# Shared-expert tiles: loads and stores moved to SP's queue, evacuation of the shared output moved to ScalarE, second bias seeded through the third sum, routing tail and pad stores rescheduled

A Trainium2 kernel in raw Bass, reviewed for correctness before it was run.

## The reference

~~~python
import numpy as np
import jax
import jax.numpy as jnp
def _softmax(x, axis=-1):
    return jax.nn.softmax(x, axis=axis)
def _gelu(x):
    return jax.nn.gelu(x, approximate=True)
def _silu(x):
    return jax.nn.silu(x)
def _sigmoid(x):
    return jax.nn.sigmoid(x)
def _layernorm(x, axis=-1, eps=1e-05):
    m = jnp.mean(x, axis=axis, keepdims=True)
    v = jnp.var(x, axis=axis, keepdims=True)
    return (x - m) / jnp.sqrt(v + eps)
def _scatter_add(tgt, idx, src, axis=0):
    return tgt.at[idx].add(src)
def _segment_sum(src, seg, n):
    return jax.ops.segment_sum(src, seg, n)
kernel_name = 'mk_seq_postln_d1_jaxref_r8_d91f28'
def setup_inputs(seed: int=0):
    np.random.seed(seed)
    _w = jnp.asarray
    def _L0_attn_setup():
        import jax, jax.numpy as jnp
        import numpy as np
        HIDDEN = 256
        HEADS = 16
        HEAD_DIM = HIDDEN // HEADS
        NEG = -10000000000.0
        key = jax.random.key(seed)
        k1, k2, k3 = jax.random.split(key, 3)
        x = jax.random.normal(k1, (2, 256, HIDDEN), dtype=jnp.float32)
        w_qkv = jax.random.normal(k2, (HIDDEN, 3 * HIDDEN), dtype=jnp.float32) / np.sqrt(HIDDEN)
        w_out = jax.random.normal(k3, (HIDDEN, HIDDEN), dtype=jnp.float32) / np.sqrt(HIDDEN)
        return {'x': x, 'w_qkv': w_qkv, 'w_out': w_out}
    _L0_attn_in = _L0_attn_setup()
    def _L0_ffn_setup():
        import jax, jax.numpy as jnp
        import numpy as np
        E = 16
        D = 256
        H = 176
        HS = 2 * 176
        TOP_K = 6
        ROUTE_SCALE = 1.0
        key = jax.random.key(seed)
        ks = jax.random.split(key, 16)
        s = 0.02
        return {'x': jax.random.normal(ks[0], (4, 128, D), dtype=jnp.float32), 'gate_w': jax.random.normal(ks[1], (E, D), dtype=jnp.float32) * s, 'gate_b': jax.random.normal(ks[2], (E,), dtype=jnp.float32) * s, 'w1': jax.random.normal(ks[3], (E, H, D), dtype=jnp.float32) * s, 'b1': jax.random.normal(ks[4], (E, H), dtype=jnp.float32) * s, 'w2': jax.random.normal(ks[5], (E, D, H), dtype=jnp.float32) * s, 'b2': jax.random.normal(ks[6], (E, D), dtype=jnp.float32) * s, 'w3': jax.random.normal(ks[7], (E, H, D), dtype=jnp.float32) * s, 'b3': jax.random.normal(ks[8], (E, H), dtype=jnp.float32) * s, 'ws1': jax.random.normal(ks[9], (HS, D), dtype=jnp.float32) * s, 'bs1': jax.random.normal(ks[10], (HS,), dtype=jnp.float32) * s, 'ws2': jax.random.normal(ks[11], (D, HS), dtype=jnp.float32) * s, 'bs2': jax.random.normal(ks[12], (D,), dtype=jnp.float32) * s, 'ws3': jax.random.normal(ks[13], (HS, D), dtype=jnp.float32) * s, 'bs3': jax.random.normal(ks[14], (HS,), dtype=jnp.float32) * s}
    _L0_ffn_in = _L0_ffn_setup()
    _d = {'L0_attn_x': _L0_attn_in['x'], 'L0_attn_w_qkv': _L0_attn_in['w_qkv'], 'L0_attn_w_out': _L0_attn_in['w_out'], 'L0_ffn_gate_w': _L0_ffn_in['gate_w'], 'L0_ffn_gate_b': _L0_ffn_in['gate_b'], 'L0_ffn_w1': _L0_ffn_in['w1'], 'L0_ffn_b1': _L0_ffn_in['b1'], 'L0_ffn_w2': _L0_ffn_in['w2'], 'L0_ffn_b2': _L0_ffn_in['b2'], 'L0_ffn_w3': _L0_ffn_in['w3'], 'L0_ffn_b3': _L0_ffn_in['b3'], 'L0_ffn_ws1': _L0_ffn_in['ws1'], 'L0_ffn_bs1': _L0_ffn_in['bs1'], 'L0_ffn_ws2': _L0_ffn_in['ws2'], 'L0_ffn_bs2': _L0_ffn_in['bs2'], 'L0_ffn_ws3': _L0_ffn_in['ws3'], 'L0_ffn_bs3': _L0_ffn_in['bs3']}
    _x0 = _d['L0_attn_x']
    _d['L0_attn_x'] = jax.random.normal(jax.random.fold_in(jax.random.key(seed), 1), (8, 512, 256), dtype=_x0.dtype)
    del _x0
    return _d
def reference(L0_attn_x, L0_attn_w_qkv, L0_attn_w_out, L0_ffn_gate_w, L0_ffn_gate_b, L0_ffn_w1, L0_ffn_b1, L0_ffn_w2, L0_ffn_b2, L0_ffn_w3, L0_ffn_b3, L0_ffn_ws1, L0_ffn_bs1, L0_ffn_ws2, L0_ffn_bs2, L0_ffn_ws3, L0_ffn_bs3):
    def _L0_attn_ref(x, w_qkv, w_out):
        import jax, jax.numpy as jnp
        import numpy as np
        HIDDEN = 256
        HEADS = 16
        HEAD_DIM = HIDDEN // HEADS
        NEG = -10000000000.0
        b, s, _ = x.shape
        qkv = x @ w_qkv
        qkv = qkv.reshape(b, s, 3, HEADS, HEAD_DIM)
        q, k, v = (qkv[:, :, 0], qkv[:, :, 1], qkv[:, :, 2])
        scale = jnp.sqrt(jnp.float32(HEAD_DIM)).astype(x.dtype)
        q = q / scale
        scores = jnp.einsum('bqhd,bkhd->bhqk', q, k)
        causal_mask = jnp.arange(s)[:, None] >= jnp.arange(s)[None, :]
        scores = jnp.where(causal_mask[None, None], scores, NEG)
        attn = jax.nn.softmax(scores, axis=-1)
        out = jnp.einsum('bhqk,bkhd->bqhd', attn, v).reshape(b, s, HIDDEN)
        return out @ w_out
    def _L0_ffn_ref(x, gate_w, gate_b, w1, b1, w2, b2, w3, b3, ws1, bs1, ws2, bs2, ws3, bs3):
        import jax, jax.numpy as jnp
        import numpy as np
        E = 16
        D = 256
        H = 176
        HS = 2 * 176
        TOP_K = 6
        ROUTE_SCALE = 1.0
        shape = x.shape
        xf = x.reshape(-1, shape[-1])
        scores = xf @ gate_w.T
        probs = jax.nn.softmax(scores.astype(jnp.float32), axis=-1)
        biased = probs + gate_b
        _, idx = jax.lax.top_k(biased, TOP_K)
        weights = jnp.take_along_axis(probs, idx, axis=1) * ROUTE_SCALE
        weights = weights.astype(x.dtype)
        onehot = jax.nn.one_hot(idx, E, dtype=weights.dtype)
        cw = jnp.einsum('tk,tke->te', weights, onehot)
        def expert_step(y, params):
            W1, B1, W2, B2, W3, B3, c = params
            h = jax.nn.silu(xf @ W1.T + B1) * (xf @ W3.T + B3)
            out = h @ W2.T + B2
            return (y + c[:, None] * out, None)
        y0 = jnp.zeros_like(xf)
        y, _ = jax.lax.scan(expert_step, y0, (w1, b1, w2, b2, w3, b3, cw.T))
        z = jax.nn.silu(xf @ ws1.T + bs1) * (xf @ ws3.T + bs3) @ ws2.T + bs2
        return (y + z).reshape(shape)
    x = L0_attn_x
    x = _layernorm(x + _L0_attn_ref(x, L0_attn_w_qkv, L0_attn_w_out), axis=-1)
    x = _layernorm(x + _L0_ffn_ref(x, L0_ffn_gate_w, L0_ffn_gate_b, L0_ffn_w1, L0_ffn_b1, L0_ffn_w2, L0_ffn_b2, L0_ffn_w3, L0_ffn_b3, L0_ffn_ws1, L0_ffn_bs1, L0_ffn_ws2, L0_ffn_bs2, L0_ffn_ws3, L0_ffn_bs3), axis=-1)
    return x
_drawn_inputs = setup_inputs
def setup_inputs(seed=0):
    import zlib
    import numpy as np
    out = dict(_drawn_inputs(seed))
    spreads = {}
    factors = {'L0_ffn_gate_w': 8.0,
     'L0_ffn_gate_b': 8.0,
     'L0_ffn_w1': 8.0,
     'L0_ffn_b1': 8.0,
     'L0_ffn_w2': 8.0,
     'L0_ffn_b2': 26.424,
     'L0_ffn_w3': 8.0,
     'L0_ffn_b3': 8.0,
     'L0_ffn_ws1': 2.863,
     'L0_ffn_bs1': 23.304,
     'L0_ffn_ws2': 2.816,
     'L0_ffn_bs2': 14.499,
     'L0_ffn_ws3': 2.832,
     'L0_ffn_bs3': 25.831}
    for name, (base, spread) in spreads.items():
        noise = np.random.default_rng([zlib.crc32(name.encode()), seed]).standard_normal(out[name].shape)
        drawn = base * np.exp(spread * noise) if base else spread * noise
        out[name] = jnp.asarray(drawn.astype(out[name].dtype))
    for name, factor in factors.items():
        out[name] = (out[name] * factor).astype(out[name].dtype)
    return out
~~~

## The kernel before

This version passed the check below.

Parts that the change does not touch are left out, as marked.

~~~python
from contextlib import ExitStack
import numpy as np
import concourse.bass as bass
from concourse import mybir
P = 128
B, S, D = 8, 512, 256
HEADS, HD = 16, 16
E, H, HS, TOP_K = 16, 176, 352, 6
KD = D // P
QT = S // P
GH = 4
NG = HEADS // GH
SUBS = 8
STACK = 6 * HD
SHIFT_ROWS = 3
Q_BLOCKS = (0, 0, 0, 1, 1, 2)
K_BLOCKS = (0, 1, 2, 0, 1, 0)
FILLS = 11
T_ALL = B * S
PAY = 276
ID_COL = D + E
CAP = T_ALL + P
UNUSED_ROW = E * CAP
PAD_RUNS = 16
BLOCKS = 207
UNROLL = 12
SUMS = 3
LAST_BLOCKS = BLOCKS % UNROLL
HR = H - P
PACK = 64
HB = 2 * P
UP, W2_AT = 2 * H, 4 * H
W_COLS = W2_AT + 2 * D
W_E = 2 * W_COLS
BIAS_ROWS = 96
ST = 3
HALF = 2
HT_TOK = HALF * P
HALVES = T_ALL // HT_TOK
HC1 = 10
DEEP = 3
PART_ROOM = 13
T1 = ST * HC1
T_SH = ST * HALVES
EPS = 1e-5
MASKED = -1e30
TAKEN = -3.0e38
TWO_ONES = float(np.array([0x3F803F80], np.uint32).view(np.float32)[0])
ABOVE_ALL = 3.3e38
PROB_FILLS = [(kt, (2 * pair + i,)) for kt in (0, 1) for pair in range(2) for i in range(2)] + [
    (kt, (2 * pair, 2 * pair + 1)) for kt in (2, 3) for pair in range(2)]
PROB_FILLS_OF_SUB = [(0, 1), (2, 3), (4, 5), (6, 7), (8,), (9,), (10,), (11,)]
SF = len(PROB_FILLS)
ST_BANKS, SM_BANKS = 2, 3
assert SF % ST_BANKS == 0
SCORE_FILLS = (
    [(3, (h,)) for h in range(4)] + [(2, (h,)) for h in range(4)] + [(1, (0, 1)), (1, (2, 3)), (0, (0, 1, 2, 3))]
)
FILLS_OF_SUB = [
# ... lines 60 to 64 left out
MISC = {
# ... lines 66 to 70 left out
REST_AT = {(0, 2): 0, (0, 3): 1, (0, 6): 2, (0, 7): 3}
PARTS_AT = {(0, 3): 0, (0, 4): 1, (0, 7): 2, (1, 0): 3}
SUM_AT = {(1, 4): 0, (1, 6): 1}
STATS_AT = {(1, 5): 0, (1, 6): 1}
INVERSE_AT = (1, 7)
NORMALIZE_AT = {(2, 1): 0, (2, 2): 1}
ROUTE_AT = {(3, 1): 0, (3, 2): 1, (3, 4): 2, (3, 5): 3, (3, 6): 4}
SOFTMAX_AT = (3, 2)
SHIFT_AT = {(0, 3): 0, (0, 5): 1, (1, 3): 0, (1, 4): 1, (2, 2): 0, (2, 3): 1, (3, 1): 0, (3, 3): 1}
SPLIT_X_AT, LOW_X_AT = (3, 1), (3, 3)
ATTEND_AT = {1: 1, 2: 2, 3: 3}
READ_AT, ROWS_AT, RECIP_AT, NORM_AT, ATTEND_FIRST_AT = 3, 5, 5, 6, 7
PE_ORDER = [
# ... lines 84 to 88 left out
MAXIMA_AHEAD = [
# ... lines 90 to 94 left out
PROBS_AHEAD = [
# ... lines 96 to 100 left out
NEXT_BATCH = ("q0", "k0", "q1", "k1", "v0", "v1")
QK = NEXT_BATCH[:4]
BATCH_BEFORE = ("t0", "t1", "p0", "p1", "x0", "x1", "r", "d")
K_BY_ACT = 1
PROLOGUE = ["q0", "k0", "q1", "k1", "v0", "v1", "m"]
EPILOGUE = list(BATCH_BEFORE)
WARM_UP, KEEP_WARM = 16, 8
WARM_FOR_STAGE, WARM_FOR_SCORES = 4, 1
SCATTERS_AT = {(0, 1): 1, (0, 4): 1, (0, 6): 1}
# ... lines 110 to 112 left out
SCATTERS_LAST = {(0, s): 1 for s in (1, 2, 3, 4, 5, 6)}
SCATTERS_LAST.update({(1, s): 1 for s in (0, 2, 3, 4, 5)})
SCATTERS_LAST.update({(2, s): 1 for s in (0, 1, 2, 3, 6, 7)})
SCATTERS_LAST.update({(3, 0): 1, (3, 1): 1, (3, 3): 1})
RANK_AT = (0, 0)
SPLIT_BIAS_AT = {(1 + n // 4, 2 * (n % 4)): n for n in range(8)}
ROWS_TILE = 1
FIRST_W_AT = {(0, 4): 0, (1, 0): 1, (1, 4): 2, (2, 0): 3, (2, 6): 4, (3, 2): 5}
EPILOGUE_AT = {2: ("t0", "t1"), 4: ("p0", "p1"), 7: ("x0", "x1"), 9: ("r",), 11: ("d",)}
NORMALIZE_TILE, SOFTMAX_TILE, STORE_X1_TILE, RANK_TILE = 6, 10, 9, 11
SCATTERS_UP_TO_INVERSE = 9
TABLE_TILES = (12, 13, 15)
PADS_FROM = 14
SCATTERS_FROM = 12
W_ITEMS = ST + E
W_ORDER = (0, 1, 14, 2, 3, 4, 5, 6, 7, 8, 9, 10, 11, 12, 13, 15)
W_ITEM_AT = {2: 6, 3: 7, 6: 8, 9: 9, 12: 10, 14: 11, 17: 12, 18: 13, 20: 14}
W_LOAD_AT = {13: 12, 15: 13, 17: 14}
W_FRONT, W_ON_SP = max(W_ITEM_AT.values()) + 1, min(W_LOAD_AT.values())
LATE_W = W_ITEMS - W_FRONT
LATE_TURNS, END_TURNS, PE_TURNS = 4, 1, 2
LATE_FROM = (0, 19, 28, 37)
LATE_W_AT = {LATE_FROM[m] + 4 + half: (m, half) for m in range(LATE_W) for half in range(2)}
LATE_LOAD_AT = {LATE_FROM[m] + half: (m, half) for m in range(LATE_W) for half in range(2)}
LATE_CHECK = 4
ON_PE = UNROLL * PE_TURNS
BIAS_LOADS = 16
BIAS_LOAD_AT = {n + 3: n for n in range(BIAS_LOADS)}
END_LOADS = BLOCKS - LAST_BLOCKS - END_TURNS * UNROLL
END_LOAD_AT = {END_LOADS + n: n for n in range(ST + 1)}
END_SPLIT_AT = {END_LOADS + 7 + 2 * i: i for i in range(ST)}
# ... lines 144 to 146 left out
AFTER_SCORES, AFTER_ATTEND, AFTER_ROUTER, AFTER_RANK, AFTER_TABLES, AFTER_SCATTER = 2, 5, 9, 12, 13, 15
FINAL_ORDER = (0, 1, 2, 3, 10, 4, 5, 11, 6, 7, 12, 8, 9, 13, 14, 15)
FINAL_FIRST = 2
FINAL_GROUPS = ((0, 4), (4, 8), (8, 12), (12, 14), (14, 16))
NORMALIZED_BEHIND = 6
FINAL_FROM, DVE_LOW_UP_TO = T1 + 6, T1 + 9
SPLIT_FIRST_X1_AT = (3, 4)
CLEARED, CONSTS = 11, 14
Y_PIECES = B - 1
Y_ROWS = P * -(-(T_ALL + P) // (P * Y_PIECES))
# ... lines 157 to 167 left out
MISC_FIRST = [k for k in MISC if has(0, k[0], MISC[k])]
# ... lines 169 to 177 left out
FILLS_BEFORE_EPILOGUE = (
# ... lines 179 to 183 left out
def postln_layer(nc, xT, x, wqk, wv, wo, gw, gb, ws, we, be, b13, b2s, out):
    fp32, f32r, bf16 = mybir.dt.float32, mybir.dt.float32r, mybir.dt.bfloat16
    i32, u32 = mybir.dt.int32, mybir.dt.uint32
    ALU, ACT, AX = mybir.AluOpType, mybir.ActivationFunctionType, mybir.AxisListType
# ... lines 188 to 190 left out
    def sem(name):
        return ctx.enter_context(nc.semaphore(name))
    def sb(name, shape, dt=fp32, where=ctx):
        return where.enter_context(nc.sbuf_tensor(name, shape, dt))
    def sa(name, shape, dt=fp32):
        return sb(name, shape, dt, phase_a)
    with ctx:
        x1_d = nc.dram_tensor("x1_d", (T_ALL + P, D), fp32).ap()
        z_d = nc.dram_tensor("z_d", (T_ALL + P, D), fp32).ap()
        y_d = nc.dram_tensor("y_d", (T_ALL + P, D), fp32).ap()
        x1T_d = nc.dram_tensor("x1T_d", (B, P, KD, S), fp32).ap()
        xs_d = nc.dram_tensor("xs_d", (E * CAP + P, PAY), fp32).ap()
        pads_d = nc.dram_tensor("pads_d", (P, PAY), fp32).ap()
# ... lines 204 to 226 left out
        XT = [sa(f"xT_{n}", [P, KD, S], f32r) for n in ("hi", "lo")]
        WQK = [sa(f"wqk_{n}", [P, KD, 4, P], f32r) for n in ("hi", "lo")]
        WV = [sa(f"wv_{n}", [P, KD, D], f32r) for n in ("hi", "lo")]
# ... lines 230 to 242 left out
        WO = [sa(f"wo_{n}", [P, KD, D], f32r) for n in ("hi", "lo")]
        GW = sa("gw_hi_lo", [P, KD, 2 * E], f32r)
# ... lines 245 to 300 left out
        W = [w_shared[:, :, n] for n in range(2)]
# ... lines 302 to 318 left out
        W_END = [w_end[:, :, n] for n in range(2)]
# ... lines 320 to 329 left out
        psum = ctx.enter_context(nc.psum_tensor("psum", [P, 8, S], fp32))
# ... lines 331 to 335 left out
        PROLOGUE_BANKS = [psum[:, n, :] for n in (2, 0, 1, 3, 6, 7)]
# ... lines 337 to 451 left out
        LAST = B - 1
        STEPS_R = 11
        STORED = 32
        SCATTERS = QT * TOP_K
        TABLE_STEPS = 11
        RANKED = 3
        def x1T_of(hc):
            return x1T_d[hc // 2, :, :, hc % 2 * HT_TOK:hc % 2 * HT_TOK + HT_TOK]
        def raw_x1T(hc):
            if hc < HC1 + 1:
                return x1T_raw[hc % 2], x1T_loaded[hc % 2], 16 * (hc // 2 + 1)
# ... lines 463 to 465 left out
        def weights_at(T):
            return W if T < T1 else W_END
        def rows_of(flat, hc):
            rows = flat[hc * HT_TOK:hc * HT_TOK + HT_TOK]
            return rows.rearrange("(p q) d -> p q d", q=HALF)
        def in_order(src, dst, hc):
            return (src[:].rearrange("p k (t q) -> p k q t", q=HALF), dst.rearrange("p k (q t) -> p k q t", q=HALF))
        def split_x1_of(T):
            return T // ST + 1 if T % ST == 1 and T // ST + 1 < HALVES else None
        def tokens_of(rows, t):
            return rows[t * S:t * S + S].rearrange("(q p) d -> p q d", p=P)
        def settle(eng, passed):
# ... lines 478 to 505 left out
        def unit_rows(i, q):
            return fin_x[i][:, q, :] if i < HC1 else sum_of(i)[:, q * D:q * D + D]
        def units_before(m, late):
            return sum((i >= HC1) == late for i in FINAL_ORDER[:m])
        @block.sync
        def _(sp):
# ... lines 512 to 536 left out
                    sp.dma_start(
                        stack_q[par][STACK + j:STACK + j + 1, GH * g:GH * g + GH, :], shift_parts[gpar][j][:]
                    ).then_inc(shift_loaded, 16)
            def set_third_sum(piece):
                rows = y_d[Y_ROWS * piece:min(Y_ROWS * piece + Y_ROWS, T_ALL + P)]
                sp.dma_start(rows.rearrange("(q p) d -> p q d", p=P),
                             pad_block[:, 0:D].unsqueeze(1).to_broadcast([P, rows.shape[0] // P, D])).then_inc(y_set, 16)
            def iteration(b, par):
                last = isinstance(b, int) and b == LAST
                first = isinstance(b, int) and b == 0
                if last:
                    load_first_chunk()
                    load_w(2)
# ... lines 550 to 576 left out
                if not first:
                    store_x1(b - 1, 1 - par)
            def store_x1(t, tp):
                sp.wait_ge(t_lo_done, 4 * t + 4)
                sp.dma_start(tokens_of(x1_d, t), x1p[tp][:, :, 0:D]).then_inc(x1_stored, 16)
                sp.dma_start(x1T_d[t], t_raw[:]).then_inc(x1_stored, 16)
            def load_w(i):
                if i >= 2:
                    sp.wait_ge(wt_lo, i - 1)
                if i < ST:
                    sp.dma_start(w_raw[i % 2][:, 0:6 * P], ws[i]).then_inc(wt_loaded[i % 2], 16)
                else:
                    sp.dma_start(w_raw[i % 2][:], we[W_ORDER[i - ST]]).then_inc(wt_loaded[i % 2], 16)
            def load_x1T(hc):
                buf, loaded, _ = raw_x1T(hc)
                sp.wait_ge(x1_stored, STORED * (hc // 2 + 2))
                sp.dma_start(buf[:], x1T_of(hc)).then_inc(loaded, 16)
            def load_first_chunk():
                sp.wait_ge(y_set, 16 * Y_PIECES)
                sp.wait_ge(part_l_done, 4 * B)
                for half in range(2):
                    sp.wait_ge(stack_loaded[half], 192 * B)
                sp.wait_ge(xT_lo_done, B + 1)
                sp.wait_ge(st_full, SF * NG * LAST + 1)
                load_w(0)
                load_w(1)
                for hc in range(2):
                    load_x1T(hc)
            def load_tables():
                sp.wait_ge(blocks_done, 1)
                for q in range(4):
                    sp.dma_start(tables[0:1, q, :], table_rows[q:q + 1, :]).then_inc(tables_loaded, 16)
            def store_pads():
                sp.wait_ge(pads_set, 16)
                sp.wait_ge(pad_rows_done, 1)
                load_tables()
                for e in range(0, E, 4):
                    rows = nc.values_load_multi_w_load_instructions(
                        pad_rows[0:1, e:e + 4], engines=[mybir.EngineType.SP], min_val=0, max_val=UNUSED_ROW,
                        skip_runtime_bounds_check_because="an expert's rows end inside its region")[1]
                    for n, r in enumerate(rows):
                        sp.wait_ge(uv_tile_full, PADS_FROM + e + n)
                        sp.dma_start(xs_d[bass.ds(r, P), :].rearrange("(a b) c -> a (b c)", a=PAD_RUNS),
                                     pads_d.rearrange("(a b) c -> a (b c)", a=PAD_RUNS)).then_inc(pad_stored, 16)
            def shared_tiles():
                for i in range(8, W_ON_SP):
                    load_w(i)
                store_pads()
            def load_blocks(j0, first, last):
                rows = []
                for q in range(0, UNROLL, 4):
                    rows += nc.values_load_multi_w_load_instructions(
                        table[0:1, bass.ds(j0 + q, 4)], engines=[mybir.EngineType.SP], min_val=0,
                        max_val=UNUSED_ROW, skip_runtime_bounds_check_because="clamped to the unused row")[1]
                if first:
                    sp.wait_ge(pad_stored, 16 * (E + 1))
                    for n in range(2):
                        sp.wait_ge(scattered[n], 16 * SCATTERS * (B // 2))
                    sp.wait_ge(x1T_lo_done, HC1 + 1)
                for k in range(blocks_of(last)):
                    if not (first and k < 4):
                        sp.wait_ge(xt_full, j0 + (k - 3))
                        sp.wait_ge(xb_used, j0 + (k - 3))
                    sp.dma_start(xb[k % 4][:], xs_d[bass.ds(rows[k], P), :]).then_inc(xb_loaded[k % 4], 16)
            def load_final(i, src, dst):
                sp.dma_start(dst[i][:], rows_of(src, i)).then_inc((fin_third_loaded if src is y_d else fin_loaded)[i], 16)
            def store_final(k):
                i = FINAL_ORDER[k]
                sp.wait_ge(fin_done, k + 1)
                sp.dma_start(rows_of(out, i), fin_x[i][:]).then_inc(out_stored, 16)
            table = tables[:].rearrange("o q j -> o (q j)")
            sp.sem_inc(x1_stored, STORED)
            sp.dma_start(bias[:], b13).then_inc(small_loaded, 16)
            sp.dma_start(b2_rows[:], b2s).then_inc(small_loaded, 16)
            load_stack(0, 0, 0)
            sp.wait_ge(xT_lo_done, 1)
            sp.dma_start(xT_raw[:], xT[1]).then_inc(xT_loaded, 16)
            load_stack(0, 0, 1)
            load_shift(0, 0, 0, 0)
            sp.wait_ge(small_loaded, 32)
            late = T_ALL + P - HC1 * HT_TOK
            sp.dma_start(z_d[HC1 * HT_TOK:T_ALL + P].rearrange("(q p) d -> p q d", p=P),
                         b2_rows[:].unsqueeze(1).to_broadcast([P, late // P, D])).then_inc(z_set, 16)
            sp.dma_start(x1_d[T_ALL:T_ALL + P], b2_rows[:]).then_inc(z_set, 16)
            sp.wait_ge(cleared, CLEARED)
            sp.wait_ge(consts, CONSTS)
            sp.dma_start(xs_d[UNUSED_ROW:UNUSED_ROW + P, :], pad_block[:]).then_inc(pad_stored, 16)
            sp.dma_start(pads_d, pad_block[:]).then_inc(pads_set, 16)
            for part in range(3):
                sp.dma_start(bias_raw[32 * part:32 * part + E, 0:UP], be).then_inc(bias_loaded, 16)
            for b in range(B):
                iteration(b, b % 2)
            shared_tiles()
# ... lines 670 to 686 left out
        def _(pe):
# ... lines 688 to 762 left out
            def project_out(misc, full, t, f):
                pe.wait_ge(t_lo_done, 4 * t + 2)
                for j in range(2):
                    qt = 2 * f + j
# ... lines 767 to 770 left out
            def route(misc, full, t):
                pe.wait_ge(t_lo_done, 4 * t + 4)
                for qt in range(QT):
                    dst = misc[:, 2 * E * qt:2 * E * qt + 2 * E]
# ... lines 775 to 818 left out
            def iteration(b, par):
                whole = isinstance(b, int)
                for g in range(NG):
                    G = 4 * b + g
# ... lines 823 to 1053 left out
        def _(act):
# ... lines 1055 to 1086 left out
            def misc_stage(b, g, stage, no, misc=None):
# ... lines 1088 to 1094 left out
                if stage in QK:
# ... lines 1096 to 1102 left out
                    copy(parts[tile % 2][0][:, tile // 2, :], misc, scale)
                    copy(rest[:, tile % 2, :], misc, scale).then_inc(misc_free[bank], 1)
                elif stage[0] == "v":
                    f = int(stage[1])
                    dst = values[(b + 1) % 2 if isinstance(b, int) else g][:, 2 * f:2 * f + 2, :, 0:HD]
                    copy(dst, misc.rearrange("p (q h d) -> p q h d", q=2, h=HEADS)).then_inc(misc_free[bank], 1)
                elif stage == "m":
                    G = 4 * b + (g + 1)
# ... lines 1111 to 1114 left out
                    copy(shift_parts[(g + 1) % 2][0][:], misc[0:E, 0:P], -1.0)
                    copy(shift[:], misc[0:E, 0:P], -1.0).then_inc(misc_free[bank], 1)
                elif stage[0] == "t":
                    k = int(stage[1])
                    if k == 0:
                        act.wait_ge(x1_stored, STORED * (t + 1))
                    transposed(misc, k).then_inc(misc_free[bank], 1)
                elif stage[0] == "x":
                    k = int(stage[1])
                    act.wait_ge(t_lo_done, 4 * t + (k + 1))
                    transposed(misc, k).then_inc(misc_free[bank], 1)
            def middle_part(nb, tile):
                act.wait_ge(rest_done, 4 * nb + (tile + 1))
                copy(parts[tile % 2][1][:, tile // 2, :], rest[:, tile % 2, :]).then_inc(part_m_done, 1)
            def read_attn(G):
                act.wait_ge(pv_done, 4 * G + 4)
                if not (isinstance(G, int) and G == 0):
                    act.wait_ge(recip_done, G)
                copy(attn_T[:], ov).then_inc(attn_T_done, 1)
            def router_softmax(t):
                act.wait_ge(router_step, STEPS_R * t + 3)
                nc.scalar.activation(expo[:], logits[:], ACT.Exp).then_inc(router_exp, 1)
            def split_x1(hc):
                src, loaded, value = raw_x1T(hc)
                act.wait_ge(loaded, value)
                if hc >= 2 and hc != HC1 + 1:
                    act.wait_ge(uv_tile_full, ST * (hc - 1))
                raw, high = in_order(src, x1T_at(hc)[:, 0], hc)
                copy(high, raw).then_inc(x1T_hi_done, 1)
            def iteration(b, par):
                whole = isinstance(b, int)
                for g in range(NG):
                    G = 4 * b + g
# ... lines 1148 to 1165 left out
            act.wait_ge(wqk_loaded, 16)
            copy(WQK[0][:].rearrange("p k t m -> p (k t m)"), wqk_raw).then_inc(w_hi_done, 1)
            split_x(0)
            act.wait_ge(w_loaded, 32)
            copy(WV[0][:].rearrange("p k n -> p (k n)"), wv_raw).then_inc(w_hi_done, 1)
            copy(WO[0][:].rearrange("p k n -> p (k n)"), wo_raw).then_inc(w_hi_done, 1)
            act.wait_ge(gw_loaded, 32)
            copy(GW[:, :, 0:E], gw_raw[:]).then_inc(w_hi_done, 1)
            for n, stage in enumerate(PROLOGUE[:-1]):
                misc_stage(-1, 0, stage, fill_of(n + 1), PROLOGUE_BANKS[n])
# ... lines 1176 to 1193 left out
            def silu(T):
                n = deep_of(T)
                act.wait_ge(uv_tile_full, T + 1)
                if T >= T1:
                    act.wait_ge(h_lo_done, T - 1)
# ... lines 1199 to 1202 left out
            def high(T):
                act.wait_ge(hidden_done, T + 1)
                if T >= T1:
                    act.wait_ge(down_done, T - 1)
                elif T >= DEEP:
                    act.wait_ge(down_done, T - DEEP + 1)
                copy(h_hi[deep_of(T)][:], hidden[deep_of(T)][:]).then_inc(h_hi_done, 1)
            def high_x(j0, k, early):
                act.wait_ge(xt_full, j0 + (k + 1))
                if not (early and k < 2):
                    act.wait_ge(uv_full, j0 + (k - 1))
                copy(xb_hi[k % 2][:], xt_ps[k % 2][:, 0:D].rearrange("p (d t) -> p d t", d=KD)).then_inc(x_hi_done, 1)
            def high_h(j0, k, early):
                act.wait_ge(ht_full, j0 + (k + 1))
                if not (early and k < 2):
                    act.wait_ge(y_full, j0 + (k - 1))
                copy(hb_hi[k % 2][:], ht_ps[k % 2][:, 0:D].rearrange("p (d t) -> p d t", d=KD)).then_inc(hb_hi_done, 1)
            def block_silu(j0, k, early):
                act.wait_ge(uv_full, j0 + (k + 1))
# ... lines 1222 to 1224 left out
            def seed_biases(j0, k, e):
                act.wait_ge(hb_done, j0 + (k + 1))
                copy(uv_ps[k % 2][:, 0:UP], bias_tab[:, bass.ds(e * UP, UP)]).then_inc(seeded, 1)
            def split_end_w(i):
                act.wait_ge(end_loaded, 16 * ST)
                copy(W_END[0][:, i], end_raw[:, i].rearrange("p (s n) -> p s n", s=6)).then_inc(end_hi, 1)
            def weigh(j0, k, adds, early):
                act.wait_ge(y_full, j0 + (k + 1))
# ... lines 1233 to 1235 left out
                elif k == 0:
                    for n in range(2):
                        act.wait_ge(z_stored[n], 16 * (HC1 // 2))
                nc.scalar.activation(y_sb[k % 4][:], y_ps[k % 2][:, 0:D], ACT.Copy,
                                     scale=combine[:, k:k + 1]).then_inc(y_out, 1)
            def late_cols(half):
                return slice(W2_AT * half, W_COLS if half else W2_AT)
            def load_late_w(m, half):
                if m == 0:
                    act.wait_ge(down_done, T1)
                else:
                    act.wait_ge(late_w_lo, 2 * m)
                cols = late_cols(half)
                act.dma_start(late_raw[:, cols], we[W_ORDER[W_FRONT - ST + m], :, cols]).then_inc(late_w_loaded[half], 16)
            def load_biases(n):
                rows = be.rearrange("(n e) u -> n (e u)", n=BIAS_LOADS)
                size = E // BIAS_LOADS * UP
                act.dma_start(bias_tab[:, n * size:n * size + size],
                              rows[n:n + 1, :].to_broadcast([P, size])).then_inc(tab_loaded, 16)
            def load_end(n):
                if n < ST:
                    act.dma_start(end_raw[:, n], ws[n]).then_inc(end_loaded, 16)
                else:
                    act.dma_start(x1T_late[0][:], x1T_of(HC1 + 1)).then_inc(late_loaded[0], 16)
            def split_late_w(m, half):
                e = W_ORDER[W_FRONT - ST + m]
                if half == 0:
                    if e == AFTER_RANK:
                        act.wait_ge(index_done, B)
                    if e == AFTER_TABLES:
                        act.wait_ge(blocks_done, 1)
                        act.wait_ge(pad_stored, 16 * (E + 1))
                        act.wait_ge(tables_loaded, 64)
                    if e == AFTER_SCATTER:
                        for n in range(2):
                            act.wait_ge(scattered[n], 16 * SCATTERS * (B // 2))
                act.wait_ge(late_w_loaded[half], 16 * (m + 1))
                copy(w_all[:, e, 0, late_cols(half)], late_raw[:, late_cols(half)]).then_inc(late_w_hi, 1)
            def weigh_before(j0, adds, k, early):
                turns = k // UNROLL
# ... lines 1276 to 1310 left out
                act.wait_ge(fin_shift_done, [first <= m for first, _ in FINAL_GROUPS].count(True))
                for q in range(HALF):
                    last = nc.scalar.activation(fin_x[i][:, q, :], unit_rows(i, q), ACT.Identity,
                                                bias=fin_shift[:, m, q:q + 1], scale=fin_rstd[:, m, q:q + 1])
                last.then_inc(fin_done, 1)
            act.wait_ge(small_loaded, 32)
            def load_x1T(hc):
                buf, loaded, _ = raw_x1T(hc)
                act.wait_ge(x1_stored, STORED * (hc // 2 + 2))
                act.wait_ge(x1T_lo_done, hc - 1)
                act.dma_start(buf[:], x1T_of(hc)).then_inc(loaded, 16)
            def load_w(i):
                act.wait_ge(wt_lo, i - 1)
                act.dma_start(w_raw[i % 2][:], we[W_ORDER[i - ST]]).then_inc(wt_loaded[i % 2], 16)
            def store_z(hc):
                act.wait_ge(z_done, hc + 1)
                act.dma_start(rows_of(z_d, hc), z_sb[hc % 2][:]).then_inc(z_stored[hc % 2], 16)
            def store_x1(t, tp):
                act.wait_ge(t_lo_done, 4 * t + 4)
                act.dma_start(tokens_of(x1_d, t), x1p[tp][:, :, 0:D]).then_inc(x1_stored, 16)
                act.dma_start(x1T_d[t], t_raw[:]).then_inc(x1_stored, 16)
            for T in range(T1):
                if T == SOFTMAX_TILE:
                    router_softmax(LAST)
                silu(T)
                if T == 0:
                    load_x1T(2)
                if T % ST == ST - 1 and T // ST + 3 < HC1 + 1:
                    load_x1T(T // ST + 3)
                if T >= 1:
                    high(T - 1)
                if split_x1_of(T) is not None:
                    split_x1(split_x1_of(T))
                if T in W_ITEM_AT:
                    split_w(W_ITEM_AT[T])
                if T in W_LOAD_AT:
                    load_w(W_LOAD_AT[T])
                epilogue(T)
                if T >= 7 and (T - 7) % ST == 0:
                    store_z((T - 7) // ST)
                if T == STORE_X1_TILE:
                    store_x1(LAST, LAST % 2)
            high(T1 - 1)
            store_z(HC1 - 2)
            store_z(HC1 - 1)
            act.wait_ge(wt_lo, W_FRONT)
            expert_nos = tables[:, 2:4, :].rearrange("o q j -> o (q j)")
            act.wait_ge(tables_loaded, 64)
            high_x(0, 0, True)
            high_x(0, 1, True)
            adds_by_turns(act, blocks)
# ... lines 1362 to 1382 left out
        def _(dve):
            def split_w(i):
                dve.wait_ge(wt_hi, i + 1)
                if i < ST:
                    nc.vector.tensor_tensor(W[1][:, i],
                                            w_raw[i % 2][:, 0:6 * P].rearrange("p (s n) -> p s n", s=6),
                                            W[0][:, i].bitcast(fp32), ALU.subtract).then_inc(wt_lo, 1)
                else:
                    e = W_ORDER[i - ST]
                    nc.vector.tensor_tensor(w_all[:, e, 1, :], w_raw[i % 2][:], w_all[:, e, 0, :].bitcast(fp32),
                                            ALU.subtract).then_inc(wt_lo, 1)
            def low_x1(hc):
                src = raw_x1T(hc)[0]
                dve.wait_ge(x1T_hi_done, hc + 1)
                raw, high = in_order(src, x1T_at(hc)[:, 0].bitcast(fp32), hc)
                low = in_order(src, x1T_at(hc)[:, 1], hc)[1]
                nc.vector.tensor_tensor(low, raw, high, ALU.subtract).then_inc(x1T_lo_done, 1)
            def maxima(G, g, f, gpar):
                qt, heads = SCORE_FILLS[f]
# ... lines 1402 to 1406 left out
            def layer_norm_stats(src, f, step, base):
# ... lines 1408 to 1414 left out
                last.then_inc(step, 1)
            def normalize(buf, done, tiles=range(QT)):
                for qt in tiles:
                    last = nc.vector.tensor_scalar(buf[:, qt, 0:D], buf[:, qt, 0:D], mean_var[:, qt, 0:1],
                                                   rstd[:, qt:qt + 1], ALU.subtract, ALU.mult)
                last.then_inc(done, 1)
            def misc_stage(b, tp, stage, no):
                t = b - 1
                if stage[0] == "p":
# ... lines 1424 to 1426 left out
                    if f == 0:
                        dve.wait_ge(xres_loaded, 16 * (t + 1))
                        if not (isinstance(t, int) and t < 2):
                            dve.wait_ge(scattered[tp], (t - tp) * (8 * SCATTERS))
                    nc.vector.tensor_tensor(x1p[tp][:, 2 * f:2 * f + 2, 0:D],
                                            banks_of(b)[bank].rearrange("p (q d) -> p q d", q=2),
                                            x_res[:, 2 * f:2 * f + 2, :], ALU.add).then_inc(misc_free[bank], 1)
            def attn_stats(b, tp, f, no):
                dve.wait_ge(misc_free[no[0]], no[1])
                layer_norm_stats(x1p[tp], f, ln_step, 4 * (b - 1))
# ... lines 1437 to 1457 left out
            def rows_recip(G):
                dve.wait_ge(rows_full, G + 1)
                rows = ov.rearrange("p (q h c) -> p q h c", q=QT, h=GH)
                nc.vector.reciprocal(recip[:], rows[:, :, :, HD]).then_inc(recip_done, 1)
            def norm_rows(G, g):
                dve.wait_ge(recip_done, G + 1)
# ... lines 1464 to 1568 left out
            def iteration(b, par):
                whole = isinstance(b, int)
                for g in range(NG):
                    G = 4 * b + g
# ... lines 1573 to 1639 left out
            def ones(n):
                rows = stack_k[n][STACK:STACK + SHIFT_ROWS, :, :].rearrange("p h t -> p (h t)").bitcast(fp32)
                nc.vector.memset(rows, TWO_ONES).then_inc(ones_set, 1)
            nc.vector.memset(biased[:, :, E:E + 2], ABOVE_ALL).then_inc(cleared, 1)
            nc.vector.memset(ones_bf[:], 1.0).then_inc(warm_set, 1)
# ... lines 1645 to 1679 left out
                                               ALU.mult).then_inc(hidden_done, 1)
            def low(T):
                dve.wait_ge(h_hi_done, T + 1)
                n = deep_of(T)
                nc.vector.tensor_tensor(h_lo[n][:], hidden[n][:], h_hi[n][:].bitcast(fp32),
                                        ALU.subtract).then_inc(h_lo_done, 1)
            def shared_out(hc):
                dve.wait_ge(down_done, ST * (hc + 1))
                if hc >= 2:
                    dve.wait_ge(z_stored[hc % 2], 16 * (hc // 2))
                nc.vector.tensor_tensor(z_sb[hc % 2][:], y_ps[hc % 2].rearrange("p (q d) -> p q d", q=HALF),
                                        b2_rows[:].unsqueeze(1).to_broadcast([P, HALF, D]), ALU.add).then_inc(z_done, 1)
            def low_x(j0, k, early):
                dve.wait_ge(x_hi_done, j0 + (k + 1))
                nc.vector.tensor_tensor(xb_lo[k % 2][:], xt_ps[k % 2][:, 0:D].rearrange("p (d t) -> p d t", d=KD),
                                        xb_hi[k % 2][:].bitcast(fp32), ALU.subtract).then_inc(x_lo_done, 1)
            def low_h(j0, k):
                dve.wait_ge(hb_hi_done, j0 + (k + 1))
# ... lines 1698 to 1733 left out
            def final_stats(m):
                i = FINAL_ORDER[m]
                if i < HC1:
                    early = units_before(m, False) + 1
                    dve.wait_ge(fin_sum, early)
                    dve.wait_ge(fin_third_loaded[i], 16)
                    nc.vector.tensor_tensor(fin_x[i][:], fin_x[i][:], fin_y[i][:], ALU.add).then_inc(fin_third, 1)
                    dve.wait_ge(fin_third, early)
                else:
# ... lines 1743 to 1751 left out
                for first, end in FINAL_GROUPS:
                    if m == end - 1:
                        units = slice(first, end)
                        dve.wait_ge(fin_mv_done, m + 1)
                        nc.vector.tensor_scalar(fin_var[:, units, :], fin_mv[:, units, :, 1], EPS, None,
                                                ALU.add).then_inc(fin_var_done, 1)
            def final_shift(k):
                units = slice(*FINAL_GROUPS[k])
# ... lines 1760 to 1762 left out
            def low_t(stage):
                no, k = epilogue_fill(stage), int(stage[1])
                dve.wait_ge(misc_free[no[0]], no[1])
                nc.vector.tensor_tensor(t_lo[:, k, :], t_raw[:, k, :], t_hi[:, k, :].bitcast(fp32),
                                        ALU.subtract).then_inc(t_lo_done, 1)
            for T in range(T1):
                for stage in EPILOGUE_AT.get(T - 1, ()):
                    if stage[0] in "tx":
                        low_t(stage)
                if T == SOFTMAX_TILE:
                    for part in range(2, 5):
                        route(LAST, LAST % 2, epilogue_fill("r"), part)
                hide(T)
                if T >= 1:
                    low(T - 1)
                if T in (NORMALIZE_TILE, SOFTMAX_TILE - 1):
                    epilogue(T)
                if split_x1_of(T) is not None:
                    low_x1(split_x1_of(T))
                if T in W_ITEM_AT:
                    split_w(W_ITEM_AT[T])
                if T >= 6 and (T - 6) % ST == 0:
                    shared_out((T - 6) // ST)
                if T not in (NORMALIZE_TILE, SOFTMAX_TILE - 1):
                    epilogue(T)
            low(T1 - 1)
            shared_out(HC1 - 2)
            shared_out(HC1 - 1)
            for k in range(2):
                low_x(0, k, True)
                weights_of(0, k)
            by_blocks(dve, blocks)
            end, k = BLOCKS - LAST_BLOCKS, LAST_BLOCKS - 1
            hide(T1)
# ... lines 1797 to 1815 left out
        def _(pool):
# ... lines 1817 to 1826 left out
            def misc_stage(b, g, stage, no):
                t = b - 1
                if stage[0] in "tx":
                    k = int(stage[1])
                    pool.wait_ge(misc_free[no[0]], no[1])
                    nc.gpsimd.tensor_tensor(t_lo[:, k, :], t_raw[:, k, :], t_hi[:, k, :].bitcast(fp32),
                                            ALU.subtract).then_inc(t_lo_done, 1)
            def last_part(nb, tile):
                part, half = parts[tile % 2], tile // 2
# ... lines 1836 to 1838 left out
            def inverse_std(ready, step, c):
                tiles = slice(0, QT)
                pool.wait_ge(ready, 4 * c + 4)
                settle(pool, passed_pool)
                nc.gpsimd.tensor_scalar(var_eps[:, tiles], mean_var[:, tiles, 1], EPS, None, ALU.add).then_inc(
                    step, 1)
                pool.wait_ge(step, 2 * c + 1)
                nc.gpsimd.tensor_tensor(rstd[:, tiles], var_eps[:, tiles], half_neg[:, tiles], ALU.pow).then_inc(
                    step, 1)
            def iteration(b, par):
                whole = isinstance(b, int)
                for g in range(NG):
                    G = 4 * b + g
# ... lines 1852 to 1869 left out
            def split_bias(step, masks):
# ... lines 1871 to 1888 left out
                elif step == 6:
                    nc.gpsimd.tensor_tensor(one_expert[:], ident_bf[0:BIAS_ROWS, 0:E], ident_bf[0:BIAS_ROWS, 32:32 + E],
                                            ALU.add).then_inc(bias_step, 1)
                else:
                    nc.gpsimd.tensor_tensor(one_expert[:], one_expert[:], ident_bf[0:BIAS_ROWS, 64:64 + E],
                                            ALU.add).then_inc(bias_step, 1)
            def scatter(t, tp, n):
                if n == 0:
                    pool.wait_ge(index_done, t + 1)
                    settle(pool, passed_pool)
                nc.gpsimd.indirect_dma_start(
                    out=xs_d[:, :], out_offset=bass.IndirectOffsetOnAxis(ap=index[tp][:, n:n + 1], axis=0),
                    in_=x1p[tp][:, n // TOP_K, :], in_offset=None).then_inc(scattered[tp], 16)
            nc.gpsimd.memset(ident[:], 0.0).then_inc(cleared, 1)
            nc.gpsimd.memset(ident_bf[:], 0.0).then_inc(cleared, 1)
# ... lines 1904 to 2049 left out
def kernel(**inputs):
# ... lines 2051 to 2054 left out
    for name, a in laid_out(inputs).items():
        a = np.ascontiguousarray(a)
        arrays[f"in_{name}"] = a
        args[name] = nc.dram_tensor(f"in_{name}", a.shape, mybir.dt.from_np(a.dtype), kind="ExternalInput").ap()
    args["out"] = nc.dram_tensor("out_0", (T_ALL, D), mybir.dt.float32, kind="ExternalOutput").ap()
# ... lines 2060 to 2063 left out
~~~

## The change

The change takes DMA issue off ScalarE in the shared-expert phase. SP now walks the same tile sequence and issues the x1 loads, weight loads, z stores, last x1 store, table loads and pad stores. Evacuating the shared output moves from VectorE to ScalarE as a plain copy. The bias that VectorE used to add there is instead written into `y_d` as its starting value, and the late rows of `z_d` start at zero. The last batch's ranking and tables move two tiles later, and pads go out two per tile from tile 19.

~~~diff
--- before.py
+++ after.py
@@ -117,19 +117,20 @@
 RANK_AT = (0, 0)
 SPLIT_BIAS_AT = {(1 + n // 4, 2 * (n % 4)): n for n in range(8)}
 ROWS_TILE = 1
 FIRST_W_AT = {(0, 4): 0, (1, 0): 1, (1, 4): 2, (2, 0): 3, (2, 6): 4, (3, 2): 5}
-EPILOGUE_AT = {2: ("t0", "t1"), 4: ("p0", "p1"), 7: ("x0", "x1"), 9: ("r",), 11: ("d",)}
-NORMALIZE_TILE, SOFTMAX_TILE, STORE_X1_TILE, RANK_TILE = 6, 10, 9, 11
+EPILOGUE_AT = {2: ("t0", "t1"), 4: ("p0", "p1"), 7: ("x0", "x1"), 9: ("r",), 13: ("d",)}
+NORMALIZE_TILE, SOFTMAX_TILE, STORE_X1_TILE, RANK_TILE = 6, 10, 9, 13
 SCATTERS_UP_TO_INVERSE = 9
-TABLE_TILES = (12, 13, 15)
-PADS_FROM = 14
+TABLE_TILES = (14, 15, 17)
+PADS_FROM = 19
 SCATTERS_FROM = 12
 W_ITEMS = ST + E
 W_ORDER = (0, 1, 14, 2, 3, 4, 5, 6, 7, 8, 9, 10, 11, 12, 13, 15)
 W_ITEM_AT = {2: 6, 3: 7, 6: 8, 9: 9, 12: 10, 14: 11, 17: 12, 18: 13, 20: 14}
-W_LOAD_AT = {13: 12, 15: 13, 17: 14}
-W_FRONT, W_ON_SP = max(W_ITEM_AT.values()) + 1, min(W_LOAD_AT.values())
+W_LOAD_AT = {3: 8, 4: 9, 7: 10, 10: 11, 13: 12, 15: 13, 18: 14}
+TABLES_TILE = 19
+W_FRONT = max(W_ITEM_AT.values()) + 1
 LATE_W = W_ITEMS - W_FRONT
 LATE_TURNS, END_TURNS, PE_TURNS = 4, 1, 2
 LATE_FROM = (0, 19, 28, 37)
 LATE_W_AT = {LATE_FROM[m] + 4 + half: (m, half) for m in range(LATE_W) for half in range(2)}
@@ -539,9 +540,9 @@
                     ).then_inc(shift_loaded, 16)
             def set_third_sum(piece):
                 rows = y_d[Y_ROWS * piece:min(Y_ROWS * piece + Y_ROWS, T_ALL + P)]
                 sp.dma_start(rows.rearrange("(q p) d -> p q d", p=P),
-                             pad_block[:, 0:D].unsqueeze(1).to_broadcast([P, rows.shape[0] // P, D])).then_inc(y_set, 16)
+                             b2_rows[:].unsqueeze(1).to_broadcast([P, rows.shape[0] // P, D])).then_inc(y_set, 16)
             def iteration(b, par):
                 last = isinstance(b, int) and b == LAST
                 first = isinstance(b, int) and b == 0
                 if last:
@@ -589,8 +590,10 @@
                     sp.dma_start(w_raw[i % 2][:], we[W_ORDER[i - ST]]).then_inc(wt_loaded[i % 2], 16)
             def load_x1T(hc):
                 buf, loaded, _ = raw_x1T(hc)
                 sp.wait_ge(x1_stored, STORED * (hc // 2 + 2))
+                if 2 <= hc < HC1 + 1:
+                    sp.wait_ge(x1T_lo_done, hc - 1)
                 sp.dma_start(buf[:], x1T_of(hc)).then_inc(loaded, 16)
             def load_first_chunk():
                 sp.wait_ge(y_set, 16 * Y_PIECES)
                 sp.wait_ge(part_l_done, 4 * B)
@@ -605,24 +608,42 @@
             def load_tables():
                 sp.wait_ge(blocks_done, 1)
                 for q in range(4):
                     sp.dma_start(tables[0:1, q, :], table_rows[q:q + 1, :]).then_inc(tables_loaded, 16)
-            def store_pads():
-                sp.wait_ge(pads_set, 16)
-                sp.wait_ge(pad_rows_done, 1)
-                load_tables()
-                for e in range(0, E, 4):
-                    rows = nc.values_load_multi_w_load_instructions(
-                        pad_rows[0:1, e:e + 4], engines=[mybir.EngineType.SP], min_val=0, max_val=UNUSED_ROW,
-                        skip_runtime_bounds_check_because="an expert's rows end inside its region")[1]
-                    for n, r in enumerate(rows):
-                        sp.wait_ge(uv_tile_full, PADS_FROM + e + n)
-                        sp.dma_start(xs_d[bass.ds(r, P), :].rearrange("(a b) c -> a (b c)", a=PAD_RUNS),
-                                     pads_d.rearrange("(a b) c -> a (b c)", a=PAD_RUNS)).then_inc(pad_stored, 16)
+            def store_z(hc):
+                sp.wait_ge(z_done, hc + 1)
+                sp.dma_start(rows_of(z_d, hc), z_sb[hc % 2][:]).then_inc(z_stored[hc % 2], 16)
+            def store_pads(first, end):
+                if first == 0:
+                    sp.wait_ge(pads_set, 16)
+                    sp.wait_ge(pad_rows_done, 1)
+                for e in range(first, end):
+                    if e % 4 == 0:
+                        pad_at[:] = nc.values_load_multi_w_load_instructions(
+                            pad_rows[0:1, e:e + 4], engines=[mybir.EngineType.SP], min_val=0, max_val=UNUSED_ROW,
+                            skip_runtime_bounds_check_because="an expert's rows end inside its region")[1]
+                    sp.wait_ge(uv_tile_full, PADS_FROM + e // 2)
+                    sp.dma_start(xs_d[bass.ds(pad_at[e % 4], P), :].rearrange("(a b) c -> a (b c)", a=PAD_RUNS),
+                                 pads_d.rearrange("(a b) c -> a (b c)", a=PAD_RUNS)).then_inc(pad_stored, 16)
             def shared_tiles():
-                for i in range(8, W_ON_SP):
-                    load_w(i)
-                store_pads()
+                padded = 0
+                load_x1T(2)
+                for T in range(T1):
+                    if T % ST == ST - 1 and T // ST + 3 < HC1 + 1:
+                        load_x1T(T // ST + 3)
+                    if T in W_LOAD_AT:
+                        load_w(W_LOAD_AT[T])
+                    if T >= 7 and (T - 7) % ST == 0:
+                        store_z((T - 7) // ST)
+                    if T == STORE_X1_TILE:
+                        store_x1(LAST, LAST % 2)
+                    if T == TABLES_TILE:
+                        load_tables()
+                    if T >= TABLES_TILE:
+                        until = min(E, 2 * (T - PADS_FROM + 1))
+                        store_pads(padded, until)
+                        padded = max(padded, until)
+                store_pads(padded, E)
             def load_blocks(j0, first, last):
                 rows = []
                 for q in range(0, UNROLL, 4):
                     rows += nc.values_load_multi_w_load_instructions(
@@ -643,8 +664,9 @@
             def store_final(k):
                 i = FINAL_ORDER[k]
                 sp.wait_ge(fin_done, k + 1)
                 sp.dma_start(rows_of(out, i), fin_x[i][:]).then_inc(out_stored, 16)
+            pad_at = []
             table = tables[:].rearrange("o q j -> o (q j)")
             sp.sem_inc(x1_stored, STORED)
             sp.dma_start(bias[:], b13).then_inc(small_loaded, 16)
             sp.dma_start(b2_rows[:], b2s).then_inc(small_loaded, 16)
@@ -653,14 +675,14 @@
             sp.dma_start(xT_raw[:], xT[1]).then_inc(xT_loaded, 16)
             load_stack(0, 0, 1)
             load_shift(0, 0, 0, 0)
             sp.wait_ge(small_loaded, 32)
-            late = T_ALL + P - HC1 * HT_TOK
-            sp.dma_start(z_d[HC1 * HT_TOK:T_ALL + P].rearrange("(q p) d -> p q d", p=P),
-                         b2_rows[:].unsqueeze(1).to_broadcast([P, late // P, D])).then_inc(z_set, 16)
             sp.dma_start(x1_d[T_ALL:T_ALL + P], b2_rows[:]).then_inc(z_set, 16)
             sp.wait_ge(cleared, CLEARED)
             sp.wait_ge(consts, CONSTS)
+            late = T_ALL + P - HC1 * HT_TOK
+            sp.dma_start(z_d[HC1 * HT_TOK:T_ALL + P].rearrange("(q p) d -> p q d", p=P),
+                         pad_block[:, 0:D].unsqueeze(1).to_broadcast([P, late // P, D])).then_inc(z_set, 16)
             sp.dma_start(xs_d[UNUSED_ROW:UNUSED_ROW + P, :], pad_block[:]).then_inc(pad_stored, 16)
             sp.dma_start(pads_d, pad_block[:]).then_inc(pads_set, 16)
             for part in range(3):
                 sp.dma_start(bias_raw[32 * part:32 * part + E, 0:UP], be).then_inc(bias_loaded, 16)
@@ -1206,8 +1228,13 @@
                     act.wait_ge(down_done, T - 1)
                 elif T >= DEEP:
                     act.wait_ge(down_done, T - DEEP + 1)
                 copy(h_hi[deep_of(T)][:], hidden[deep_of(T)][:]).then_inc(h_hi_done, 1)
+            def shared_out(hc):
+                act.wait_ge(down_done, ST * (hc + 1))
+                if hc >= 2:
+                    act.wait_ge(z_stored[hc % 2], 16 * (hc // 2))
+                copy(z_sb[hc % 2][:], y_ps[hc % 2].rearrange("p (q d) -> p q d", q=HALF)).then_inc(z_done, 1)
             def high_x(j0, k, early):
                 act.wait_ge(xt_full, j0 + (k + 1))
                 if not (early and k < 2):
                     act.wait_ge(uv_full, j0 + (k - 1))
@@ -1313,47 +1340,28 @@
                     last = nc.scalar.activation(fin_x[i][:, q, :], unit_rows(i, q), ACT.Identity,
                                                 bias=fin_shift[:, m, q:q + 1], scale=fin_rstd[:, m, q:q + 1])
                 last.then_inc(fin_done, 1)
             act.wait_ge(small_loaded, 32)
-            def load_x1T(hc):
-                buf, loaded, _ = raw_x1T(hc)
-                act.wait_ge(x1_stored, STORED * (hc // 2 + 2))
-                act.wait_ge(x1T_lo_done, hc - 1)
-                act.dma_start(buf[:], x1T_of(hc)).then_inc(loaded, 16)
-            def load_w(i):
-                act.wait_ge(wt_lo, i - 1)
-                act.dma_start(w_raw[i % 2][:], we[W_ORDER[i - ST]]).then_inc(wt_loaded[i % 2], 16)
             def store_z(hc):
                 act.wait_ge(z_done, hc + 1)
                 act.dma_start(rows_of(z_d, hc), z_sb[hc % 2][:]).then_inc(z_stored[hc % 2], 16)
-            def store_x1(t, tp):
-                act.wait_ge(t_lo_done, 4 * t + 4)
-                act.dma_start(tokens_of(x1_d, t), x1p[tp][:, :, 0:D]).then_inc(x1_stored, 16)
-                act.dma_start(x1T_d[t], t_raw[:]).then_inc(x1_stored, 16)
             for T in range(T1):
                 if T == SOFTMAX_TILE:
                     router_softmax(LAST)
                 silu(T)
-                if T == 0:
-                    load_x1T(2)
-                if T % ST == ST - 1 and T // ST + 3 < HC1 + 1:
-                    load_x1T(T // ST + 3)
                 if T >= 1:
                     high(T - 1)
                 if split_x1_of(T) is not None:
                     split_x1(split_x1_of(T))
                 if T in W_ITEM_AT:
                     split_w(W_ITEM_AT[T])
-                if T in W_LOAD_AT:
-                    load_w(W_LOAD_AT[T])
+                if T >= 6 and (T - 6) % ST == 0:
+                    shared_out((T - 6) // ST)
                 epilogue(T)
-                if T >= 7 and (T - 7) % ST == 0:
-                    store_z((T - 7) // ST)
-                if T == STORE_X1_TILE:
-                    store_x1(LAST, LAST % 2)
             high(T1 - 1)
-            store_z(HC1 - 2)
-            store_z(HC1 - 1)
+            for hc in (HC1 - 2, HC1 - 1):
+                shared_out(hc)
+                store_z(hc)
             act.wait_ge(wt_lo, W_FRONT)
             expert_nos = tables[:, 2:4, :].rearrange("o q j -> o (q j)")
             act.wait_ge(tables_loaded, 64)
             high_x(0, 0, True)
@@ -1682,14 +1690,8 @@
                 dve.wait_ge(h_hi_done, T + 1)
                 n = deep_of(T)
                 nc.vector.tensor_tensor(h_lo[n][:], hidden[n][:], h_hi[n][:].bitcast(fp32),
                                         ALU.subtract).then_inc(h_lo_done, 1)
-            def shared_out(hc):
-                dve.wait_ge(down_done, ST * (hc + 1))
-                if hc >= 2:
-                    dve.wait_ge(z_stored[hc % 2], 16 * (hc // 2))
-                nc.vector.tensor_tensor(z_sb[hc % 2][:], y_ps[hc % 2].rearrange("p (q d) -> p q d", q=HALF),
-                                        b2_rows[:].unsqueeze(1).to_broadcast([P, HALF, D]), ALU.add).then_inc(z_done, 1)
             def low_x(j0, k, early):
                 dve.wait_ge(x_hi_done, j0 + (k + 1))
                 nc.vector.tensor_tensor(xb_lo[k % 2][:], xt_ps[k % 2][:, 0:D].rearrange("p (d t) -> p d t", d=KD),
                                         xb_hi[k % 2][:].bitcast(fp32), ALU.subtract).then_inc(x_lo_done, 1)
@@ -1768,9 +1770,9 @@
             for T in range(T1):
                 for stage in EPILOGUE_AT.get(T - 1, ()):
                     if stage[0] in "tx":
                         low_t(stage)
-                if T == SOFTMAX_TILE:
+                if T == SOFTMAX_TILE + 1:
                     for part in range(2, 5):
                         route(LAST, LAST % 2, epilogue_fill("r"), part)
                 hide(T)
                 if T >= 1:
@@ -1780,15 +1782,11 @@
                 if split_x1_of(T) is not None:
                     low_x1(split_x1_of(T))
                 if T in W_ITEM_AT:
                     split_w(W_ITEM_AT[T])
-                if T >= 6 and (T - 6) % ST == 0:
-                    shared_out((T - 6) // ST)
                 if T not in (NORMALIZE_TILE, SOFTMAX_TILE - 1):
                     epilogue(T)
             low(T1 - 1)
-            shared_out(HC1 - 2)
-            shared_out(HC1 - 1)
             for k in range(2):
                 low_x(0, k, True)
                 weights_of(0, k)
             by_blocks(dve, blocks)
~~~

## The check

The check is the build for the chip, then a run in the instruction-level simulator with its race detector on. The run must end, and the outputs must be finite and agree with the reference within bounds. The ways it can end:

A. it passes
B. a data race: two accesses to the same memory (SBUF, PSUM or DRAM) that nothing orders, a PSUM bank conflict among them
C. a semaphore race: a wait that different increments can meet, or an increment or clear that is not ordered with a wait and can change what the wait sees
D. deadlock or hang: instructions wait on each other for ever, whether the build finds the cycle, the simulator stops, or the run times out
E. NaN or inf turns up in an output or on the way
F. wrong values: finite, but they differ from the reference by more than the check allows
G. a read of memory that was never written or still holds another tile's data, or an access out of bounds
H. the build refuses the kernel: no space, an operand or instruction that the hardware rules do not allow, or a check of the builder such as low-precision accumulation
I. the chip stops the program with an error

## The review, before the run

**SP as one in-order queue (most risk).** Previously nothing in the tile loop needed SP after `load_w(11)`. Now a stalled SP wait holds back later loads and stores, so each wait was matched to the tile that satisfies it.
- `load_w`: items 8..14 are issued at SP tiles 3, 4, 7, 10, 13, 15, 18. Each waits `wt_lo >= i - 1`, met by items 6..12 at DVE tiles 2, 3, 6, 9, 12, 14, 17. Items 8..14 are consumed at 6, 9, 12, 14, 17, 18, 20, always later.
- `load_x1T(hc)`, hc 3..10, is issued at tiles 2, 5, ..., 23 and waits `x1T_lo_done >= hc - 1`, met at tiles 1, 4, ..., 22. It is used at tiles 7, 10, ..., 28. Chunk 2 needs only chunk 0's low part. The added wait also protects the raw buffer from being overwritten.
- `store_z(hc)` at tile 7+3hc needs ScalarE's tile 6+3hc. Its buffer is needed again at 12+3hc.
- `store_x1(LAST)` at tile 9 needs `t_lo_done >= 32`, reached at DVE tile 8.
- `load_tables` at tile 19 needs `blocks_done`, whose last table tile is 17. Pads wait `uv_tile_full` 19..26 at SP tiles 19..26.

Every enabling event lies at an earlier tile, so no cycle appears.

**ScalarE's `shared_out`.** At tile T it waits `down_done >= T - 3`. `high(T-1)` has just waited for exactly that count, so this wait cannot newly block. The PE reuses `y_ps[hc % 2]` for chunk hc from tile 3hc; `shared_out(hc-2)` runs at ScalarE tile 3hc, before the `high(3hc)` that this down projection needs anyway. The last call needs `down(29)`, which depends on `high(29)` and DVE's `low(29)`; both precede it or are independent of it.

**`z_sb` and `z_stored`.** SP stores chunks 0..7 and ScalarE stores 8 and 9. `shared_out(8)` and `shared_out(9)` wait for 64 on their own semaphore, exactly four SP stores, before ScalarE adds the fifth. The final wait of 80 has one meaning. ScalarE is now the only engine raising `z_done`.

**Orderings lost by moving code.**
- DVE no longer waits for `down_done >= 30` before the blocks. `low_x` waits on `x_hi_done`, which ScalarE raises after `shared_out(9)`.
- `h_lo` reuse is still ordered: `low` follows `high`, which waits on `down_done`.
- ScalarE no longer waits on `x1_stored` in its own loads, and `load_end` reads chunk 11 (batch 5) without a wait. The `t0` stage waits `STORED * (t + 1)` = 256, which covers batches up to 6.
- `split_x1` overwrites its high buffer only after `uv_tile_full >= ST * (hc - 1)`.

**Pads.** `until` runs 2, 4, ..., 16 over tiles 19..26, so all sixteen go out once and `pad_stored` reaches 16·17. `pad_at` is refilled at e = 0, 4, 8, 12, and slice assignment keeps the enclosing list. Expert 13's late weights still wait for `pad_stored` and `tables_loaded` before covering the table area.

**Values.** The bias is counted once: `y_d` holds it for all rows, early `z_d` is the raw output and late `z_d` is zero. `pad_block[:, 0:D]` already served as the zero source for `y_d`, and its read now follows the `cleared` and `consts` waits. `b2_rows` is loaded before any `y_d` piece. The broadcast shapes are 13 row groups for late `z_d` and at most 5 per `y_d` piece. The swapped `z_set` stores still total 32.

**Routing.** Route parts run at DVE tile 11 after the softmax at 10. The ranking is at 13 and the tables at 14, 15 and 17. Expert 9, likely the first over router storage, is split at 18.

**Least trusted.** The wait for `blocks_done` and `pad_rows_done` at SP tile 19. The code that raises them is left out, and a producer later than that tile would now stall the z stores and x1 loads. Storage shared with `z_sb`, now written by ScalarE, is the second.

A 75%, B 6%, C 3%, D 8%, E 0.5%, F 3%, G 1%, H 3%, I 0.5%

Forecast: A

## The result

The version passed the check. It also gave the right result on a Trainium2 chip.

## Why

The version passed the check and gave the right result on the chip, so no ordering below was seen to fail. No run with a part left out is shown. Each "would have" below is therefore read from the code and was not run.

**SP's queue.** SP now walks tiles 0 to 29 in order, so each of its waits must be raised by work that needs nothing SP issues later.
- `load_w(14)` stands at SP tile 18 and waits for `wt_lo` at 13, which is item 12. VectorE splits item 12 at tile 17, and SP loaded it at tile 13, earlier in the same queue. Had `load_w(14)` been listed before `load_w(12)`, SP would have stood at a wait that only its own later load could satisfy.
- `load_x1T(10)` stands at tile 23 and waits for `x1T_lo_done` at 9, which is chunk 8. VectorE makes chunk 8's low part at tile 22, and `split_x1(10)` comes at tile 28.
- At tile 19, `store_z(4)` comes before `load_tables`, so only later stores and loads hang on `blocks_done`. The first of these that the tiles need is `load_x1T(9)` at SP tile 20, for the split at ScalarE tile 25. The run shows that `blocks_done` and `pad_rows_done` arrive without needing that. Their producers are in lines left out.

**The moved evacuation.** `shared_out(hc)` runs on ScalarE at tile T = 6 + 3·hc and waits for `down_done` at T − 3. For chunks 0 to 7, `high(T-1)` in the same tile has already waited for that count, so those calls add no new wait on PE. After the loop, `high(T1 - 1)` has waited for chunk 8's count of 27. Chunk 9's wait for 30 is a new direct one, though the old `store_z(HC1 - 1)` on ScalarE already waited for that count through `z_done`. The VectorE version is gone, and ScalarE alone raises `z_done`.

**Two issuers on one semaphore.** SP stores chunks 0 to 7, at tiles 7, 10, ..., 28. ScalarE stores chunks 8 and 9 after the loop. Before ScalarE fills the buffer for chunk 8 it executes `act.wait_ge(z_stored[hc % 2], 16 * (hc // 2))`, which is 64, exactly SP's four stores on that semaphore. Only then does it issue the fifth. Without that wait, nothing printed would have ordered ScalarE's refill of the buffer after SP's store of chunk 6 had read it, and the two issuers' stores could have been in flight together on one semaphore.

**VectorE's lost wait.** VectorE no longer waits for `down_done` at 30 before the blocks. Its `low_x` waits for `x_hi_done`, which ScalarE raises after `shared_out(HC1 - 1)`, and that call waits for 30.

**The bias.** Each token row must receive it once.
- `y_d` now starts as `b2_rows` over all 4224 rows: six pieces of 640 and one of 384.
- Late `z_d` starts from `pad_block[:, 0:D]`, 13 row groups. That block was the old start of `y_d` in the version that passed.
- Early `z_d` is the bare copy of `y_ps`.

Leaving `b2_rows` in late `z_d` as well would have counted the bias twice on those rows. The read of `pad_block` was also moved below `sp.wait_ge(cleared, CLEARED)` and `sp.wait_ge(consts, CONSTS)`. Those two waits order it after the block is set. The two `z_set` stores still add up to 32.

**Pads.** `until` runs 2, 4, ..., 16 over tiles 19 to 26, so sixteen stores go out. With the unused block that makes `16 * (E + 1)`, the count that `load_blocks` and `split_late_w` wait for.

**Not settled.** The PE's own waits on `y_ps`, the bodies that use `TABLE_TILES`, and the overlays of the weight storage are left out. Their correctness rests on the two runs alone.

## On a chip

The simulator's timing is not the chip's, and the Trainium skill's page "DMA: Bandwidth & Descriptors" warns that two DMAs in flight on one semaphore can fill each other's count. In the printed code each `z_stored` semaphore has one store in flight at a time, because `shared_out` waits for the previous one before refilling the buffer. The chip run did give the right result, but neither run isolates this point.

## The review in hindsight

The review was right to forecast a pass. The deciding step was matching each SP wait to the tile that satisfies it: "Every enabling event lies at an earlier tile, so no cycle appears." That treated SP as an in-order queue, which is where moving DMA issue off ScalarE could have hung.

The `z_stored` count of 64 before ScalarE's own store and the once-only accounting of the bias answered the main semaphore and value risks from printed lines, though part of the final sum is in lines left out.

At least two statements rest on names and not on visible code: that the last table tile, 17, raises `blocks_done`, and that expert 9 is "the first over router storage". The review flagged the first as least trusted and gave the second only as likely. The first did not prove wrong; the second is wrong by the layout, where router storage begins under expert 10.

## What to carry to other kernels

When DMA issue moves to another engine's queue, list that queue's waits in order and check that each is raised by work needing nothing queued behind it. When two engines issue DMAs on one semaphore and a wait takes less than their total, show that the second issuer adds its own only after the earlier increments have been waited for. When a bias or seed moves from one buffer to another, count its contributions for every range of rows, and check that a wait orders each new read after the write of its source.
